# A change to a kernel

A Trainium2 kernel in raw Bass. Each change is traced through the code before it is run; then its result is given, and at the end why.

## The inputs

From the reference program:

~~~python
kernel_name = 'mk_adaln_d1_jaxref_r8_0240f4'
_drawn_inputs = setup_inputs
def setup_inputs(seed: int=0):
    np.random.seed(seed)
    _w = jnp.asarray
    def _L0_attn_setup():
        import jax, jax.numpy as jnp
        import numpy as np
        N_LAYER = 12
        N_HEAD = 16
        N_EMBD = 128
        key = jax.random.key(seed)
        k0, k1, k2 = jax.random.split(key, 3)
        B, T, C = (4, 256, N_EMBD)
        inputs_embeds = jax.random.normal(k0, (B, T, C), dtype=jnp.float32)
        Wqkv = jax.random.normal(k1, (N_LAYER, 3 * C, C), dtype=jnp.float32) * 0.0002
        bqkv = jnp.zeros((N_LAYER, 3 * C), dtype=jnp.float32)
        Wproj = jax.random.normal(k2, (N_LAYER, C, C), dtype=jnp.float32) * 0.0002
        bproj = jnp.zeros((N_LAYER, C), dtype=jnp.float32)
        return {'inputs_embeds': inputs_embeds, 'Wqkv': Wqkv, 'bqkv': bqkv, 'Wproj': Wproj, 'bproj': bproj}
    _L0_attn_in = _L0_attn_setup()
    def _L0_ffn_setup():
        import jax, jax.numpy as jnp
        import numpy as np
        TOP_K = 2
        EPS = 1e-09
        key = jax.random.key(seed)
        ks = jax.random.split(key, 6)
        B, T, D, H, E = (4, 256, 128, 256, 8)
        x = jax.random.normal(ks[0], (B, T, D), dtype=jnp.float32)
        Wg = jax.random.normal(ks[1], (E, D), dtype=jnp.float32) * 0.02
        W1 = jax.random.normal(ks[2], (E, 2 * H, D), dtype=jnp.float32) * 0.02
        b1 = jax.random.normal(ks[3], (E, 2 * H), dtype=jnp.float32) * 0.02
        Wo = jax.random.normal(ks[4], (D, H), dtype=jnp.float32) * 0.02
        bo = jax.random.normal(ks[5], (D,), dtype=jnp.float32) * 0.02
        return {'x': x, 'Wg': Wg, 'W1': W1, 'b1': b1, 'Wo': Wo, 'bo': bo}
    _L0_ffn_in = _L0_ffn_setup()
    _L0_c = _w((lambda *s: np.random.randn(*s).astype(np.float32) * 0.05)(8, 128))
    _L0_wmod = _w((lambda *s: np.random.randn(*s).astype(np.float32) * 0.05)(128, 6 * 128) * 128 ** (-0.5))
    _d = {'L0_attn_inputs_embeds': _L0_attn_in['inputs_embeds'], 'L0_attn_Wqkv': _L0_attn_in['Wqkv'], 'L0_attn_bqkv': _L0_attn_in['bqkv'], 'L0_attn_Wproj': _L0_attn_in['Wproj'], 'L0_attn_bproj': _L0_attn_in['bproj'], 'L0_ffn_Wg': _L0_ffn_in['Wg'], 'L0_ffn_W1': _L0_ffn_in['W1'], 'L0_ffn_b1': _L0_ffn_in['b1'], 'L0_ffn_Wo': _L0_ffn_in['Wo'], 'L0_ffn_bo': _L0_ffn_in['bo'], 'L0_c': _L0_c, 'L0_wmod': _L0_wmod}
    _x0 = _d['L0_attn_inputs_embeds']
    _d['L0_attn_inputs_embeds'] = jax.random.normal(jax.random.fold_in(jax.random.key(seed), 1), (8, 256, 128), dtype=_x0.dtype)
    del _x0
    return _d
def setup_inputs(seed=0):
    import zlib
    import numpy as np
    out = dict(_drawn_inputs(seed))
    spreads = {'L0_attn_bqkv': (0.0, 0.8), 'L0_attn_bproj': (0.0, 0.1)}
    factors = {'L0_attn_Wqkv': 8.0,
     'L0_attn_Wproj': 8.0,
     'L0_ffn_Wg': 8.0,
     'L0_ffn_W1': 8.0,
     'L0_ffn_b1': 23.559,
     'L0_ffn_Wo': 8.0,
     'L0_ffn_bo': 26.937}
    for name, (base, spread) in spreads.items():
        noise = np.random.default_rng([zlib.crc32(name.encode()), seed]).standard_normal(out[name].shape)
        drawn = base * np.exp(spread * noise) if base else spread * noise
        out[name] = jnp.asarray(drawn.astype(out[name].dtype))
    for name, factor in factors.items():
        out[name] = (out[name] * factor).astype(out[name].dtype)
    return out
~~~

## The kernel

This version passes the check below. Parts that the changes do not touch are left out, as marked.

~~~python
from contextlib import ExitStack
import numpy as np
import concourse.bass as bass
from concourse import mybir
P = 128
ALU = mybir.AluOpType
ACT = mybir.ActivationFunctionType
AX = mybir.AxisListType
F32 = mybir.dt.float32
F32R = mybir.dt.float32r
LN_EPS = 1e-5
TOPK_EPS = 1e-9
N_HEAD = 16
MIN_GATE = 0.25
def adaln_attention_moe(nc, x, w_layer, b_kv, wg_t, w1_t, b1_t, wo_t, bo_row, c_t, wmod, consts, sel, out):
    NTOK, C = x.shape
    L = w_layer.shape[0]
    E = wg_t.shape[1]
    H1 = w1_t.shape[2]
    HID = H1 // 2
    NJ = HID // P
    B = c_t.shape[1]
    NT = NTOK // P
    TPB = NT // B
    NP = B // 2
    TPP = 2 * TPB
    CH = TPP * P
    assert C == P and CH == 512 and NJ == 2 and L % 2 == 0 and L > 2
    with ExitStack() as ctx:
        def sb(name, shape, dt=F32):
            return ctx.enter_context(nc.sbuf_tensor(name, shape, dt))
        def sem(name):
            return ctx.enter_context(nc.semaphore(name))
        def f32(ap):
            return ap.bitcast(F32)
        bank = ctx.enter_context(nc.psum_tensor("bank", [P, NP, 512], F32))
        half = ctx.enter_context(nc.psum_tensor("half", [P, NP, 512], F32))
        spread_banks, out_bank, back_bank = half[:, 0:2], half[:, 2, :], half[:, 3, :]
        last_out, last_back = (half[:, 2, :], half[:, 0, :]), (half[:, 3, :], half[:, 1, :])
        FRONT, REAR = range(0, NP // 2), range(NP // 2, NP)
# ... lines 41 to 46 left out
        x_sb = sb("x_sb", [P, NT, P])
        c_sb = sb("c_sb", [P, B])
# ... lines 49 to 56 left out
        WCOLS = 4 * P
        w_raw = sb("w_raw", [P, 2, WCOLS + 2])
        bkv_raw = sb("bkv_raw", [P, 2, 2 * P])
        w_hi = sb("w_hi", [P, 2, WCOLS], F32R)
        w_lo = sb("w_lo", [P, 2, WCOLS], F32R)
        bkv = sb("bkv", [P, 2, 2 * P])
        inv_c, b_one = sb("inv_c", [P, 2]), sb("b_one", [P, 2])
        b_mean = sb("b_mean", [P, 2, 2])
        sig_c = sb("sig_c", [P, B])
        silu_c = sb("silu_c", [P, B])
# ... lines 67 to 73 left out
        rstd = sb("rstd", [P, NT])
        mean_rstd = sb("mean_rstd", [P, NT])
        shift = sb("shift", [P, NT])
# ... lines 77 to 100 left out
        comb_r = sb("comb_r", [P, NT, E], F32R)
        comb_t = sb("comb_t", [2 * E, NTOK], F32R)
        kv_flat = kv[:].rearrange("p q b n -> p (q b n)")
        x_flat = x_sb[:].rearrange("p t c -> p (t c)")
        sig = kv_flat[:, 0:2 * CH].rearrange("p (s c) -> p s c", s=2)
        ff_t = kv_flat[:, 2 * CH:3 * CH]
        g = x_flat[:, 0:NJ * CH].rearrange("p (j c) -> p j c", j=NJ)
        acc = gv[:].rearrange("p q n -> p (q n)").rearrange("p (j c) -> p j c", j=NJ)
        gm = [m[:].rearrange("p t c -> p (t c)")[:, k * CH * NJ:(k + 1) * CH * NJ]
              .rearrange("p (j c) -> p j c", j=NJ) for m in (w, w_t) for k in range(2)]
        names = """w_in bkv_in w_ready out_ready out_stored consts_built rstd_done mean_rstd_done shift_done
            w_split w1_round w1_ready mv_done eps_done small_in sel_ready w1_in t_ready gm_ready wo_done
            acc_step mv2_done eps2_done rstd2_done shift2_done h_hi_ready h_split_rear w_done wt_mm
            mod_copied gram_mm t_hi_ready wt_copied gram_copied kv_done q_done kv_ready q_ready gv_done
            gv_ready m_done m_ready s_done s_hi_ready s_ready t_done wmod_in silu_done mod_mm const_in
            tg_t_ready tg_mm tg_ready attn_mm z2_dve z2_act h_mm h_ready logit_mm comb_mm sig_ready b_done
            g_ready a_done cb_done ff_ready back_done h_split comb_split comb_copied c_in silu_sig t_made
            t_grown below_top gate_exp mod_step stats_done x1_ready stats2_done logit_copied gate_step""".split()
        S = {n: sem(n) for n in names}
        block = ctx.enter_context(nc.Block())
        def count(layer, p):
            return layer * NP + (p + 1)
        def first_chunk(n):
            return isinstance(n, int) and n == 0
        def chunk(n, size):
            return slice(n * size, (n + 1) * size) if isinstance(n, int) else bass.ds(n * size, size)
        x_in = [sem(f"x_in{p}") for p in range(NP)]
        @block.sync
        def _(sp):
            def load_x(p):
                sp.dma_start(x_sb[:, p * TPP:(p + 1) * TPP, :],
                             x[p * CH:(p + 1) * CH].rearrange("(t p) c -> p t c", p=P)).then_inc(x_in[p], 16)
            def load_layer(layer, slot):
                sp.dma_start(w_raw[:, slot, :], w_layer[layer]).then_inc(S["w_in"], 16)
                sp.dma_start(bkv_raw[:, slot, :], b_kv[layer].partition_broadcast(P)).then_inc(S["bkv_in"], 16)
            load_x(0)
            load_x(1)
            load_layer(0, 0)
            load_x(2)
            load_x(3)
            sp.wait_ge(S["w_in"], 16)
            sp.wait_ge(S["bkv_in"], 16)
            load_layer(1, 1)
            with sp.Fori(0, L // 2 - 1) as i:
                for slot in range(2):
                    prepared = sp.snap(i * 2 + (slot + 1))
                    landed = sp.snap(i * 32 + 16 * (slot + 2))
                    sp.wait_ge(x_in[0], 16)
                    sp.wait_ge(S["w_ready"], prepared)
                    sp.wait_ge(S["w_in"], landed)
                    sp.wait_ge(S["bkv_in"], landed)
                    load_layer(i * 2 + (slot + 2), slot)
            out_v = out.rearrange("(n t p) c -> n p t c", t=TPP, p=P)
            for n in range(NP - 1):
                sp.wait_ge(S["out_ready"], n + 1)
                sp.dma_start(out_v[n], x1[:, n * TPP:(n + 1) * TPP, :]).then_inc(S["out_stored"], 16)
            for b in range(2):
                sp.wait_ge(S["out_ready"], NP + b)
                tiles = slice((NP - 1) * TPP + b * TPB, (NP - 1) * TPP + (b + 1) * TPB)
                sp.dma_start(out_v[NP - 1][:, b * TPB:(b + 1) * TPB, :], x1[:, tiles, :]
                             ).then_inc(S["out_stored"], 16)
            sp.wait_ge(S["out_stored"], 16 * (NP + 1))
        @block.gpsimd
        def _(pool):
            nc.gpsimd.memset(neg_half[:], -0.5)
            nc.gpsimd.memset(inv_c[:], 1.0 / P).then_inc(S["consts_built"], 1)
            pool.wait_ge(S["consts_built"], 1)
            def make_rstd(p, mv_sem, eps_sem, rstd_sem):
                tiles = slice(p * TPP, (p + 1) * TPP)
                pool.wait_ge(S[mv_sem], (p + 1) * TPP)
                nc.gpsimd.tensor_scalar(var_eps[:, tiles], mean_var[:, tiles, 1], LN_EPS, None,
                                        ALU.add).then_inc(S[eps_sem], 1)
                pool.wait_ge(S[eps_sem], p + 1)
                nc.gpsimd.tensor_tensor(rstd[:, tiles], var_eps[:, tiles], neg_half[:, 0:TPP],
                                        ALU.pow).then_inc(S[rstd_sem], 1)
            def make_shift(p):
                tiles = slice(p * TPP, (p + 1) * TPP)
                pool.wait_ge(S["rstd_done"], p + 1)
                nc.gpsimd.tensor_tensor(mean_rstd[:, tiles], mean_var[:, tiles, 0], rstd[:, tiles],
                                        ALU.mult).then_inc(S["mean_rstd_done"], 1)
                pool.wait_ge(S["mean_rstd_done"], p + 1)
                nc.gpsimd.tensor_scalar(shift[:, tiles], mean_rstd[:, tiles], -1.0, 1.0,
                                        ALU.mult, ALU.add).then_inc(S["shift_done"], 1)
            def prepare(layer, slot, expert=None):
                pool.wait_ge(S["w_in"], layer * 16 + 16)
                pool.wait_ge(S["bkv_in"], layer * 16 + 16)
                nc.gpsimd.tensor_tensor(b_mean[:, slot, :], w_raw[:, slot, WCOLS:WCOLS + 2], inv_c[:], ALU.mult)
                nc.gpsimd.tensor_scalar(bkv[:, slot, :], bkv_raw[:, slot, :], 1.0 / P, None, ALU.mult)
                nc.gpsimd.tensor_copy(w_hi[:, slot, :], w_raw[:, slot, 0:WCOLS]).then_inc(S["w_split"], 1)
                pool.wait_ge(S["w_split"], layer + 1)
                nc.gpsimd.tensor_tensor(w_lo[:, slot, :], w_raw[:, slot, 0:WCOLS], f32(w_hi[:, slot, :]),
                                        ALU.subtract).then_inc(S["w_ready"], 1)
                if expert is not None:
                    of = bass.ds(expert, 1)
                    nc.gpsimd.tensor_copy(w1_hi[:, of, :], w1_sb[:, of, :]).then_inc(S["w1_round"], 1)
                    pool.wait_ge(S["w1_round"], expert + 1)
                    nc.gpsimd.tensor_tensor(b_one[:], inv_c[:], inv_c[:], ALU.mult)
                    nc.gpsimd.tensor_tensor(w1_lo[:, of, :], w1_sb[:, of, :], f32(w1_hi[:, of, :]),
                                            ALU.subtract).then_inc(S["w1_ready"], 1)
            make_rstd(0, "mv_done", "eps_done", "rstd_done")
            make_shift(0)
            make_rstd(1, "mv_done", "eps_done", "rstd_done")
            make_shift(1)
            prepare(0, 0)
            for p in REAR:
                make_rstd(p, "mv_done", "eps_done", "rstd_done")
                make_shift(p)
            prepare(1, 1)
            pool.wait_ge(S["small_in"], 80)
            nc.gpsimd.tensor_copy(sel_r[:], sel_raw[:].rearrange("k (e p) -> k e p", e=E)
                                  ).then_inc(S["sel_ready"], 1)
            pool.wait_ge(S["w1_in"], 16)
            with pool.Fori(0, E // 2) as i:
                for slot in range(2):
                    pool.wait_ge(S["t_ready"], (i * 2 + (slot + 2)) * NP)
                    prepare(i * 2 + (slot + 2), slot, expert=i * 2 + slot)
            for layer in range(E + 2, L):
                pool.wait_ge(S["t_ready"], layer * NP)
                prepare(layer, layer % 2)
            def add_expert(n, e):
                pool.wait_ge(S["gm_ready"], n * E + (e + 1))
                if e == 1:
                    if not first_chunk(n):
                        pool.wait_ge(S["wo_done"], n)
                    nc.gpsimd.tensor_tensor(acc, gm[0], gm[1], ALU.add).then_inc(S["acc_step"], 1)
                else:
                    pool.wait_ge(S["acc_step"], n * (E - 1) + (e - 1))
                    nc.gpsimd.tensor_tensor(acc, acc, gm[e % 4], ALU.add).then_inc(S["acc_step"], 1)
            def minus_mean(p):
                make_rstd(p, "mv2_done", "eps2_done", "rstd2_done")
                tiles = slice(p * TPP, (p + 1) * TPP)
                pool.wait_ge(S["rstd2_done"], p + 1)
                nc.gpsimd.tensor_tensor(mean_rstd[:, tiles], mean_var[:, tiles, 0], rstd[:, tiles],
                                        ALU.mult).then_inc(S["mean_rstd_done"], 1)
                pool.wait_ge(S["mean_rstd_done"], NP + (p + 1))
                nc.gpsimd.tensor_scalar(shift[:, tiles], mean_rstd[:, tiles], -1.0, None,
                                        ALU.mult).then_inc(S["shift2_done"], 1)
            def rest_h(p):
                pool.wait_ge(S["h_hi_ready"], p + 1)
                toks = slice(p * CH, (p + 1) * CH)
                nc.gpsimd.tensor_tensor(h_lo[:, toks], h_t[:, toks], f32(h_hi[:, toks]),
                                        ALU.subtract).then_inc(S["h_split_rear"], 1)
            for p in FRONT:
                minus_mean(p)
# ... lines 245 to 255 left out
            def chunk_tail(n):
                for e in range(3, E):
                    add_expert(n, e)
            def next_head(n):
                for e in range(1, 3):
                    add_expert(n, e)
# ... lines 262 to 267 left out
        @block.tensor
        def _(pe):
            def split_mm(dst, a_hi, a_lo, b_hi, b_lo):
                nc.tensor.matmul(dst, a_hi, b_hi, start=True, stop=False)
                nc.tensor.matmul(dst, a_hi, b_lo, start=False, stop=False)
                return nc.tensor.matmul(dst, a_lo, b_hi, start=False, stop=True)
            def turn_tiles(dst, tiles):
                for t, tile in enumerate(tiles):
                    last = nc.tensor.transpose(dst[:, t * P:(t + 1) * P], tile, ident)
                return last
            def moments(pairs):
                for p in pairs:
                    pe.wait_ge(S["w_done"], (p + 1) * TPP)
                    turn_tiles(bank[:, p], [w[:, p * TPP + t, :] for t in range(TPP)]).then_inc(S["wt_mm"], 1)
                    if p == 0:
                        pe.wait_ge(S["mod_copied"], 1)
                    for b in range(2):
                        for t in range(TPB):
                            tile = w[:, p * TPP + b * TPB + t, :]
                            last = nc.tensor.matmul(half[:, p, b * P:(b + 1) * P], tile, tile,
                                                    start=(t == 0), stop=(t == TPB - 1))
                    last.then_inc(S["gram_mm"], 1)
            WQ, WKV, WP = slice(0, P), slice(P, 3 * P), slice(3 * P, 4 * P)
            def make_kvq(pairs, layer, slot, first=False):
                if pairs is FRONT:
                    pe.wait_ge(S["w_ready"], layer + 1)
                for p in pairs:
                    pe.wait_ge(S["t_hi_ready"], count(layer, p))
                    if first:
                        pe.wait_ge(S["wt_copied"], p + 1)
                        pe.wait_ge(S["gram_copied"], p + 1)
                    outs = [bank[:, p, b * 2 * P:(b + 1) * 2 * P] for b in range(2)]
                    for b in range(2):
                        hi = t_hi[:, p, b * P:(b + 1) * P]
                        nc.tensor.matmul(outs[b], hi, w_hi[:, slot, WKV], start=(b == 0), stop=False,
                                         skip_group_check=True)
                        nc.tensor.matmul(outs[b], hi, w_lo[:, slot, WKV], start=False, stop=False,
                                         skip_group_check=True)
                    q = half[:, p, 0:2 * P]
                    nc.tensor.matmul(q, w_hi[:, slot, WQ], t_hi[:, p, :], start=True, stop=False)
                    nc.tensor.matmul(q, w_lo[:, slot, WQ], t_hi[:, p, :], start=False, stop=False)
                    pe.wait_ge(S["t_ready"], count(layer, p))
                    for b in range(2):
                        last = nc.tensor.matmul(outs[b], t_lo[:, p, b * P:(b + 1) * P], w_hi[:, slot, WKV],
                                                start=False, stop=(b == 1), skip_group_check=True)
                    last.then_inc(S["kv_done"], 1)
                    nc.tensor.matmul(q, w_hi[:, slot, WQ], t_lo[:, p, :], start=False,
                                     stop=True).then_inc(S["q_done"], 1)
            def make_gv(pairs, layer):
                for p in pairs:
                    pe.wait_ge(S["kv_ready"], count(layer, p))
                    pe.wait_ge(S["q_ready"], count(layer, p))
                    for b in range(2):
                        last = nc.tensor.matmul(half[:, p, (2 + b) * P:(3 + b) * P], gram[:, 2 * p + b, :],
                                                kv[:, p, b, P:2 * P], start=True, stop=True)
                    last.then_inc(S["gv_done"], 1)
            def make_m(pairs, layer):
                for p in pairs:
                    pe.wait_ge(S["gv_ready"], count(layer, p))
                    for b in range(2):
                        last = nc.tensor.matmul(bank[:, p, b * P:(b + 1) * P], kv[:, p, b, 0:P],
                                                gv[:, p, b * P:(b + 1) * P], start=True, stop=True)
                    last.then_inc(S["m_done"], 1)
            def make_s(pairs, layer):
                for p in pairs:
                    pe.wait_ge(S["m_ready"], count(layer, p))
                    for b in range(2):
                        tb = slice(b * P, (b + 1) * P)
                        last = nc.tensor.matmul(bank[:, p, (2 + b) * P:(3 + b) * P], m_heads[:, p, tb],
                                                q_t[:, p, tb], start=True, stop=True)
                    last.then_inc(S["s_done"], 1)
            def make_t(pairs, layer, slot):
                for p in pairs:
                    pe.wait_ge(S["s_hi_ready"], count(layer, p))
                    grown = half[:, p, 0:2 * P]
                    nc.tensor.matmul(grown, w_hi[:, slot, WP], s_hi[:, p, :], start=True, stop=False)
                    nc.tensor.matmul(grown, w_lo[:, slot, WP], s_hi[:, p, :], start=False, stop=False)
                    pe.wait_ge(S["s_ready"], count(layer, p))
                    nc.tensor.matmul(grown, w_hi[:, slot, WP], s_lo[:, p, :], start=False,
                                     stop=True).then_inc(S["t_done"], 1)
# ... lines 348 to 355 left out
                make_gv(REAR, layer)
                make_t(FRONT, layer, slot)
                make_m(REAR, layer)
            pe.wait_ge(S["wmod_in"], 16)
            pe.wait_ge(S["silu_done"], 1)
            for j in range(6):
                last = nc.tensor.matmul(half[:, 0, j * B:(j + 1) * B], wmod_sb[:, j * P:(j + 1) * P], silu_c[:],
                                        start=True, stop=True)
            last.then_inc(S["mod_mm"], 1)
            pe.wait_ge(S["const_in"], 16)
            moments(FRONT)
            make_kvq(FRONT, 0, 0, first=True)
            make_gv(FRONT, 0)
            make_m(FRONT, 0)
            moments(REAR)
            make_s(FRONT, 0)
            make_kvq(REAR, 0, 0, first=True)
            make_t(FRONT, 0, 0)
            make_gv(REAR, 0)
            make_m(REAR, 0)
            with pe.Fori(0, L // 2 - 1) as i:
                for slot in (1, 0):
                    layer_step(i * 2 + (2 - slot), slot)
            layer_step(L - 1, 1)
            def turn_gain(pairs):
                for p in pairs:
                    pe.wait_ge(S["tg_t_ready"], p + 1)
                    turn_tiles(half[:, p], [tg_t[:, 2 * p + b, :] for b in range(2)]).then_inc(S["tg_mm"], 1)
            def attend(pairs):
                for p in pairs:
                    pe.wait_ge(S["tg_ready"], p + 1)
                    for t in range(TPP):
                        last = nc.tensor.matmul(half[:, p, t * P:(t + 1) * P], w_t[:, p * TPP + t, :],
                                                tg[:, 2 * p + t // TPB, :], start=True, stop=True)
                    last.then_inc(S["attn_mm"], 1)
            def turn_z(p):
                if p == 1:
                    pe.wait_ge(S["z2_dve"], TPP)
                else:
                    pe.wait_ge(S["z2_act"], TPP * (1 if p == 0 else p))
                turn_tiles(half[:, p], [z[:, p * TPP + t, :] for t in range(TPP)]).then_inc(S["h_mm"], 1)
            def logits(p):
                pe.wait_ge(S["h_ready"], 2 * (p + 1))
                for t in range(TPP):
                    tile = p * TPP + t
                    last = nc.tensor.matmul(half[:, p, t * E:(t + 1) * E], h_t[:, tile * P:(tile + 1) * P],
                                            wg_sb[:], start=True, stop=True)
                last.then_inc(S["logit_mm"], 1)
            def turn_weights(pairs):
                for p in pairs:
                    turn_tiles(half[0:2 * E, p], [comb[:, p * TPP + t, :] for t in range(TPP)]
                               ).then_inc(S["comb_mm"], 1)
# ... lines 408 to 421 left out
            def spread(n, e):
                nc.tensor.matmul(spread_banks[:, e % 2, :], sel_r[:, e, :], comb_t[:, chunk(n, CH)],
                                 start=True, stop=True).then_inc(S["cb_done"], 1)
            def project(n):
                pe.wait_ge(S["acc_step"], n * (E - 1) + (E - 1))
                for j in range(NJ):
                    nc.tensor.matmul(out_bank, wo_sb[:, j, :], acc[:, j, :], start=(j == 0), stop=False)
                nc.tensor.matmul(out_bank, bo_sb[:], f32(comb_t[:, chunk(n, CH)]), start=False,
                                 stop=True).then_inc(S["wo_done"], 1)
            def back(n):
                pe.wait_ge(S["ff_ready"], n * 2 + 2)
                turn_tiles(back_bank, [ff_t[:, t * P:(t + 1) * P] for t in range(TPP)]
                           ).then_inc(S["back_done"], 1)
# ... lines 435 to 474 left out
            for e in range(3, E):
                hidden(1, e)
                spread(1, e)
                if e == 5:
                    pe.wait_ge(S["comb_split"], 2)
                    pe.wait_ge(S["out_ready"], 1)
                    turn_weights(REAR)
            pe.wait_ge(S["h_split_rear"], 2)
            pe.wait_ge(S["comb_copied"], NP)
            for e in range(2):
# ... lines 485 to 504 left out
            n = NP - 1
            pe.wait_ge(S["acc_step"], n * (E - 1) + (E - 2))
            pe.wait_ge(S["gm_ready"], n * E + (E - 1))
            for b in range(2):
# ... lines 509 to 525 left out
        def _(act):
            act.dma_start(c_sb[:], c_t).then_inc(S["c_in"], 16)
            act.dma_start(wmod_sb[:], wmod).then_inc(S["wmod_in"], 16)
            act.dma_start(const_sb[:], consts).then_inc(S["const_in"], 16)
            act.wait_ge(S["c_in"], 16)
            nc.scalar.activation(sig_c[:], c_sb[:], ACT.Sigmoid).then_inc(S["silu_sig"], 1)
            act.dma_start(wg_sb[:], wg_t).then_inc(S["small_in"], 16)
            act.dma_start(b1_sb[:], b1_t).then_inc(S["small_in"], 16)
            act.dma_start(wo_sb[:], wo_t).then_inc(S["small_in"], 16)
            act.dma_start(bo_sb[:], bo_row.partition_broadcast(2 * E)).then_inc(S["small_in"], 16)
            act.dma_start(sel_raw[:], sel).then_inc(S["small_in"], 16)
            act.dma_start(w1_sb[:], w1_t.rearrange("e c h -> c e h")).then_inc(S["w1_in"], 16)
            def tokens(pairs):
                for p in pairs:
                    act.wait_ge(S["shift_done"], p + 1)
                    for t in range(p * TPP, (p + 1) * TPP):
                        nc.scalar.activation(w[:, t, :], x_sb[:, t, :], ACT.Identity, bias=shift[:, t:t + 1],
                                             scale=rstd[:, t:t + 1]).then_inc(S["w_done"], 1)
            def copy_wt(pairs):
                for p in pairs:
                    act.wait_ge(S["wt_mm"], p + 1)
                    nc.scalar.activation(w_t[:, p * TPP:(p + 1) * TPP, :],
                                         bank[:, p, :].rearrange("p (t c) -> p t c", t=TPP),
                                         ACT.Copy).then_inc(S["wt_copied"], 1)
            def first_t_hi(pairs):
                for p in pairs:
                    act.wait_ge(S["t_made"], 2 * (p + 1))
                    nc.scalar.activation(t_hi[:, p, :], t_whole[:, p, :], ACT.Copy).then_inc(S["t_hi_ready"], 1)
            def copy_q(pairs, layer, slot):
                for p in pairs:
                    act.wait_ge(S["q_done"], count(layer, p))
                    nc.scalar.activation(q_t[:, p, :], half[:, p, 0:2 * P], ACT.Identity,
                                         bias=b_mean[:, slot, 0:1]).then_inc(S["q_ready"], 1)
            def copy_gv(pairs, layer):
                for p in pairs:
                    act.wait_ge(S["gv_done"], count(layer, p))
                    nc.scalar.activation(gv[:, p, :], half[:, p, 2 * P:4 * P], ACT.Copy).then_inc(S["gv_ready"], 1)
            def round_s(pairs, layer):
                for p in pairs:
                    act.wait_ge(S["s_done"], count(layer, p))
                    nc.scalar.activation(s_hi[:, p, :], bank[:, p, 2 * P:4 * P],
                                         ACT.Copy).then_inc(S["s_hi_ready"], 1)
            def round_t(pairs, layer):
                for p in pairs:
                    act.wait_ge(S["t_grown"], count(layer, p))
                    nc.scalar.activation(t_hi[:, p, :], t_whole[:, p, :], ACT.Copy).then_inc(S["t_hi_ready"], 1)
            def normalise(p):
                act.wait_ge(S["shift2_done"], p + 1)
                for t in range(p * TPP, (p + 1) * TPP):
                    nc.scalar.activation(z[:, t, :], x1[:, t, :], ACT.Identity, bias=shift[:, t:t + 1],
                                         scale=rstd[:, t:t + 1]).then_inc(S["z2_act"], 1)
            def gain_t(pairs):
                for p in pairs:
                    act.wait_ge(S["t_grown"], count(L - 1, p))
                    for b in range(2 * p, 2 * p + 2):
                        last = nc.scalar.activation(tg_t[:, b, :], t_first[:, b, :], ACT.Copy,
                                                    scale=gates[:, 0, b:b + 1])
                    last.then_inc(S["tg_t_ready"], 1)
            def layer_step(layer, slot, last=False):
                copy_q(FRONT, layer, slot)
                round_s(REAR, layer - 1)
                copy_gv(FRONT, layer)
                round_t(REAR, layer - 1)
                copy_q(REAR, layer, slot)
                round_s(FRONT, layer)
                copy_gv(REAR, layer)
                if not last:
                    round_t(FRONT, layer)
            tokens(FRONT)
            first_t_hi(FRONT)
            copy_wt(FRONT)
            copy_q(FRONT, 0, 0)
            copy_gv(FRONT, 0)
            tokens(REAR)
            first_t_hi(REAR)
            copy_wt(REAR)
            round_s(FRONT, 0)
            copy_q(REAR, 0, 0)
            round_t(FRONT, 0)
            copy_gv(REAR, 0)
            with act.Fori(0, L // 2 - 1) as i:
                for slot in (1, 0):
                    layer_step(i * 2 + (2 - slot), slot)
            layer_step(L - 1, 1, last=True)
            def copy_gain(pairs):
                for p in pairs:
                    act.wait_ge(S["tg_mm"], p + 1)
                    nc.scalar.activation(tg[:, 2 * p:2 * p + 2, :],
                                         half[:, p, 0:2 * P].rearrange("p (b c) -> p b c", b=2),
                                         ACT.Copy).then_inc(S["tg_ready"], 1)
            def modulate(p):
                act.wait_ge(S["h_mm"], p + 1)
                for b in range(2):
                    i_b = 2 * p + b
                    toks = slice(i_b * TPB * P, (i_b + 1) * TPB * P)
                    nc.scalar.activation(h_t[:, toks], half[:, p, b * TPB * P:(b + 1) * TPB * P], ACT.Identity,
                                         bias=mod[:, 3, i_b:i_b + 1],
                                         scale=one_cb[:, i_b:i_b + 1]).then_inc(S["h_ready"], 1)
                act.wait_ge(S["h_ready"], 2 * (p + 1))
                nc.scalar.activation(h_hi[:, p * CH:(p + 1) * CH], h_t[:, p * CH:(p + 1) * CH],
                                     ACT.Copy).then_inc(S["h_hi_ready"], 1)
            def exponentials(k, pairs):
                tiles = slice(pairs[0] * TPP, (pairs[-1] + 1) * TPP)
                act.wait_ge(S["below_top"], k + 1)
                nc.scalar.activation(work[:, 1, tiles], work[:, 0, tiles], ACT.Exp).then_inc(S["gate_exp"], 1)
            def sigmoids(n, e):
                for j in range(NJ):
                    u = e * NJ + j
                    slot = u % 2
                    act.wait_ge(S["b_done"], n * (E * NJ) + (u + 1))
                    if not (first_chunk(n) and u < 2):
                        act.wait_ge(S["g_ready"], n * (E * NJ) + (u - 1))
                    nc.scalar.activation(sig[:, slot, :], bank[:, 2 * slot, :], ACT.Sigmoid,
                                         bias=b1_sb[:, e, NJ + j:NJ + j + 1]).then_inc(S["sig_ready"], 1)
            def gate_out(n):
                act.wait_ge(S["wo_done"], n + 1)
                for b in range(2):
                    batch = n * 2 + b
                    col = gates[:, 1, batch:batch + 1] if isinstance(n, int) else gates[:, 1, bass.ds(batch, 1)]
                    nc.scalar.activation(ff_t[:, b * TPB * P:(b + 1) * TPB * P],
                                         out_bank[:, b * TPB * P:(b + 1) * TPB * P], ACT.Identity,
                                         scale=col).then_inc(S["ff_ready"], 1)
            gain_t(FRONT)
            round_s(REAR, L - 1)
# ... lines 650 to 682 left out
                    sigmoids(i + 1, e)
                gate_out(i)
                sigmoids(i + 1, 2)
            for e in range(3, E):
                sigmoids(NP - 1, e)
            for b in range(2):
                act.wait_ge(S["wo_done"], NP + b)
                batch = 2 * (NP - 1) + b
                nc.scalar.activation(ff_t[:, b * 2 * P:(b + 1) * 2 * P], last_out[b][:, 0:2 * P], ACT.Identity,
                                     scale=gates[:, 1, batch:batch + 1]).then_inc(S["ff_ready"], 1)
        @block.vector
        def _(dve):
            dve.wait_ge(S["c_in"], 16)
            dve.wait_ge(S["silu_sig"], 1)
            nc.vector.tensor_tensor(silu_c[:], c_sb[:], sig_c[:], ALU.mult).then_inc(S["silu_done"], 1)
            def statistics(src, p, stats_sem, mv_sem):
                for t in range(p * TPP, (p + 1) * TPP):
                    nc.vector.bn_stats(stats[:, t, :], src[:, t, :]).then_inc(S[stats_sem], 1)
                for t in range(p * TPP, (p + 1) * TPP):
                    dve.wait_ge(S[stats_sem], t + 1)
                    nc.vector.bn_aggr(mean_var[:, t, :], stats[:, t, :]).then_inc(S[mv_sem], 1)
            def modulation():
                dve.wait_ge(S["mod_mm"], 1)
                nc.vector.tensor_copy(mod[:], half[:, 0, 0:6 * B].rearrange("p (j b) -> p j b", b=B)
                                      ).then_inc(S["mod_copied"], 1)
                dve.wait_ge(S["mod_copied"], 1)
                nc.vector.tensor_scalar(one_ca[:], mod[:, 1, :], 1.0, None, ALU.add).then_inc(S["mod_step"], 1)
                nc.vector.tensor_scalar(sa_mean[:], mod[:, 0, :], 1.0 / P, None, ALU.mult).then_inc(S["mod_step"], 1)
                nc.vector.tensor_scalar(one_cb[:], mod[:, 4, :], 1.0, None, ALU.add)
                g2 = mod[:, 2:6:3, :]
                nc.vector.tensor_scalar(sign2[:], g2, 0.0, -0.5, ALU.is_ge, ALU.add)
                nc.vector.tensor_scalar(negated[:], g2, -1.0, None, ALU.mult).then_inc(S["mod_step"], 1)
                dve.wait_ge(S["mod_step"], 3)
                nc.vector.tensor_tensor(size2[:], g2, negated[:], ALU.max).then_inc(S["mod_step"], 1)
                dve.wait_ge(S["mod_step"], 4)
                nc.vector.tensor_scalar(negated[:], size2[:], MIN_GATE, 2.0, ALU.max,
                                        ALU.mult).then_inc(S["mod_step"], 1)
                dve.wait_ge(S["mod_step"], 5)
                nc.vector.tensor_tensor(gates[:], sign2[:], negated[:], ALU.mult)
            def first_t(pairs):
                for b in range(2 * pairs[0], 2 * pairs[-1] + 2):
                    nc.vector.tensor_scalar(t_first[:, b, :], center, one_ca[:, b:b + 1], sa_mean[:, b:b + 1],
                                            ALU.mult, ALU.add).then_inc(S["t_made"], 1)
            def copy_gram(pairs):
                for p in pairs:
                    dve.wait_ge(S["gram_mm"], p + 1)
                    nc.vector.tensor_copy(gram[:, 2 * p:2 * p + 2, :],
                                          half[:, p, 0:2 * P].rearrange("p (b c) -> p b c", b=2)
                                          ).then_inc(S["gram_copied"], 1)
            def first_t_lo(pairs):
                for p in pairs:
                    dve.wait_ge(S["t_hi_ready"], p + 1)
                    nc.vector.tensor_tensor(t_lo[:, p, :], t_whole[:, p, :], f32(t_hi[:, p, :]),
                                            ALU.subtract).then_inc(S["t_ready"], 1)
            mask_pair = head_mask[:, None, :].broadcast_to([P, 2, P])
            def copy_kv(pairs, layer, slot):
                bias = bkv[:, slot, None, :].broadcast_to([P, 2, 2 * P])
                if pairs is FRONT:
                    dve.wait_ge(S["w_ready"], layer + 1)
                for p in pairs:
                    dve.wait_ge(S["kv_done"], count(layer, p))
                    nc.vector.tensor_tensor(kv[:, p], bank[:, p, :].rearrange("p (b n) -> p b n", b=2), bias,
                                            ALU.add).then_inc(S["kv_ready"], 1)
            def mask_m(pairs, layer):
                for p in pairs:
                    dve.wait_ge(S["m_done"], count(layer, p))
                    nc.vector.tensor_tensor(m_heads[:, p, :].rearrange("p (b n) -> p b n", b=2),
                                            bank[:, p, 0:2 * P].rearrange("p (b n) -> p b n", b=2), mask_pair,
                                            ALU.mult).then_inc(S["m_ready"], 1)
            def rest_s(pairs, layer):
                for p in pairs:
                    dve.wait_ge(S["s_hi_ready"], count(layer, p))
                    nc.vector.tensor_tensor(s_lo[:, p, :], bank[:, p, 2 * P:4 * P], f32(s_hi[:, p, :]),
                                            ALU.subtract).then_inc(S["s_ready"], 1)
            def grow_t(pairs, layer, slot):
                for p in pairs:
                    dve.wait_ge(S["t_done"], count(layer, p))
                    nc.vector.scalar_tensor_tensor(out=t_whole[:, p, :], in0=half[:, p, 0:2 * P],
                                                   scalar=b_mean[:, slot, 1:2], in1=t_whole[:, p, :],
                                                   op0=ALU.add, op1=ALU.add).then_inc(S["t_grown"], 1)
            def rest_t(pairs, layer):
                for p in pairs:
                    dve.wait_ge(S["t_hi_ready"], count(layer, p) + NP)
                    nc.vector.tensor_tensor(t_lo[:, p, :], t_whole[:, p, :], f32(t_hi[:, p, :]),
                                            ALU.subtract).then_inc(S["t_ready"], 1)
            def layer_step(layer, slot, last=False):
                copy_kv(FRONT, layer, slot)
                rest_s(REAR, layer - 1)
                grow_t(REAR, layer - 1, 1 - slot)
                rest_t(REAR, layer - 1)
                mask_m(FRONT, layer)
                copy_kv(REAR, layer, slot)
                rest_s(FRONT, layer)
                grow_t(FRONT, layer, slot)
                if not last:
                    rest_t(FRONT, layer)
                mask_m(REAR, layer)
            dve.wait_ge(x_in[0], 16)
            statistics(x_sb, 0, "stats_done", "mv_done")
            dve.wait_ge(x_in[1], 16)
            statistics(x_sb, 1, "stats_done", "mv_done")
            modulation()
            dve.wait_ge(S["const_in"], 16)
            first_t(FRONT)
            copy_gram([0])
            first_t_lo([0])
            copy_gram([1])
            first_t_lo([1])
            copy_kv(FRONT, 0, 0)
            dve.wait_ge(x_in[2], 16)
            statistics(x_sb, 2, "stats_done", "mv_done")
            mask_m(FRONT, 0)
            dve.wait_ge(x_in[3], 16)
            statistics(x_sb, 3, "stats_done", "mv_done")
            first_t(REAR)
            rest_s(FRONT, 0)
            copy_gram(REAR)
            first_t_lo(REAR)
            copy_kv(REAR, 0, 0)
            grow_t(FRONT, 0, 0)
            rest_t(FRONT, 0)
            mask_m(REAR, 0)
            with dve.Fori(0, L // 2 - 1) as i:
                for slot in (1, 0):
                    layer_step(i * 2 + (2 - slot), slot)
            layer_step(L - 1, 1, last=True)
            rest_s(REAR, L - 1)
            def new_tokens(p):
                dve.wait_ge(S["attn_mm"], p + 1)
                nc.vector.tensor_tensor(x1[:, p * TPP:(p + 1) * TPP, :],
                                        half[:, p, :].rearrange("p (t c) -> p t c", t=TPP),
                                        x_sb[:, p * TPP:(p + 1) * TPP, :], ALU.add).then_inc(S["x1_ready"], 1)
                dve.wait_ge(S["x1_ready"], p + 1)
                statistics(x1, p, "stats2_done", "mv2_done")
            def normalise(p):
                dve.wait_ge(S["rstd2_done"], p + 1)
                for t in range(p * TPP, (p + 1) * TPP):
                    nc.vector.tensor_scalar(z[:, t, :], x1[:, t, :], mean_var[:, t, 0:1], rstd[:, t:t + 1],
                                            ALU.subtract, ALU.mult).then_inc(S["z2_dve"], 1)
            def rest_h(p):
                dve.wait_ge(S["h_hi_ready"], p + 1)
                toks = slice(p * CH, (p + 1) * CH)
                nc.vector.tensor_tensor(h_lo[:, toks], h_t[:, toks], f32(h_hi[:, toks]),
                                        ALU.subtract).then_inc(S["h_split"], 1)
            def copy_logits(p):
                dve.wait_ge(S["logit_mm"], p + 1)
                nc.vector.tensor_copy(score[:, p * TPP:(p + 1) * TPP, :],
                                      half[:, p, 0:TPP * E].rearrange("p (t e) -> p t e", e=E)
                                      ).then_inc(S["logit_copied"], 1)
            step = [0]
            def done(ins):
                step[0] += 1
                ins.then_inc(S["gate_step"], 1)
                dve.wait_ge(S["gate_step"], step[0])
            class Router:
                def __init__(self, pairs):
                    self.pairs = pairs
                    self.tiles = slice(pairs[0] * TPP, (pairs[-1] + 1) * TPP)
                    self.shape = [P, len(pairs) * TPP, E]
                    self.top, self.total, self.place, self.second, self.two, self.inv = (
                        small[:, k, self.tiles] for k in range(6))
                    self.below, self.score, self.is1, self.is2, self.rest = (
                        work[:, k, self.tiles] for k in range(5))
                    self.logit = score[:, self.tiles]
                    self.ranks = rank[:, None, :].broadcast_to(self.shape)
                def spread(self, column):
                    return column[:, :, None].broadcast_to(self.shape)
                def first_place(self, below, where):
                    done(nc.vector.scalar_tensor_tensor(out=where, in0=below, scalar=0.0, in1=self.ranks,
                                                        op0=ALU.is_ge, op1=ALU.mult))
                    done(nc.vector.tensor_reduce(self.place, where, AX.X, ALU.max))
                    done(nc.vector.tensor_tensor(where, where, self.spread(self.place), ALU.is_equal))
                def find_first(self):
                    dve.wait_ge(S["logit_copied"], self.pairs[-1] + 1)
                    done(nc.vector.tensor_reduce(self.top, self.logit, AX.X, ALU.max))
                    nc.vector.tensor_tensor(self.below, self.logit, self.spread(self.top),
                                            ALU.subtract).then_inc(S["below_top"], 1)
                    dve.wait_ge(S["below_top"], 1 if self.pairs is FRONT else 2)
                    self.first_place(self.below, self.is1)
                def find_second(self):
                    done(nc.vector.scalar_tensor_tensor(out=self.rest, in0=self.is1, scalar=-3e38,
                                                        in1=self.logit, op0=ALU.mult, op1=ALU.add))
                    done(nc.vector.tensor_reduce(self.second, self.rest, AX.X, ALU.max))
                    done(nc.vector.tensor_tensor(self.rest, self.rest, self.spread(self.second), ALU.subtract))
                    self.first_place(self.rest, self.is2)
                def weigh(self, k):
# ... lines 869 to 879 left out
                    nc.vector.tensor_tensor(comb[:, self.tiles, E:2 * E], self.is1, f32(comb_r[:, self.tiles]),
                                            ALU.subtract).then_inc(S["comb_split"], 1)
            def copy_weights(pairs):
                for p in pairs:
                    dve.wait_ge(S["comb_mm"], p + 1)
                    nc.vector.tensor_copy(comb_t[:, p * CH:(p + 1) * CH], half[0:2 * E, p, :]
                                          ).then_inc(S["comb_copied"], 1)
# ... lines 887 to 905 left out
            def finish(n):
                dve.wait_ge(S["back_done"], n + 1)
                tiles = chunk(n, TPP)
                nc.vector.tensor_tensor(x1[:, tiles, :], back_bank.rearrange("p (t c) -> p t c", t=TPP),
                                        x1[:, tiles, :], ALU.add).then_inc(S["out_ready"], 1)
# ... lines 911 to 964 left out
def kernel(L0_attn_inputs_embeds, L0_attn_Wqkv, L0_attn_bqkv, L0_attn_Wproj, L0_attn_bproj, L0_ffn_Wg, L0_ffn_W1,
# ... lines 966 to 990 left out
    args = [nc.dram_tensor(name, a.shape, mybir.dt.from_np(a.dtype), kind="ExternalInput").ap()
            for name, a in arrays.items()]
    out = nc.dram_tensor("out", arrays["x"].shape, F32, kind="ExternalOutput").ap()
# ... lines 994 to 997 left out
~~~

## The check

Each version is built for the chip and then run in the instruction-level simulator with its race detector on. The run must end, and the outputs must be finite and agree with the reference within bounds. A version can fail by a data race, a semaphore race, a deadlock, NaN or inf, wrong values, a read of memory that it has not written, or a refusal by the build. The simulator fills memory that was never written with NaN and refuses most reads of bytes that still belong to an earlier tile.

## Change 1, to the kernel above

~~~diff
--- before.py
+++ after.py
@@ -110,7 +110,7 @@
               .rearrange("p (j c) -> p j c", j=NJ) for m in (w, w_t) for k in range(2)]
         names = """w_in bkv_in w_ready out_ready out_stored consts_built rstd_done mean_rstd_done shift_done
             w_split w1_round w1_ready mv_done eps_done small_in sel_ready w1_in t_ready gm_ready wo_done
-            acc_step mv2_done eps2_done rstd2_done shift2_done h_hi_ready h_split_rear w_done wt_mm
+            acc_step mv2_done eps2_done rstd2_done shift2_done h_hi_ready h_split_rear w_act w_dve bias_ready wt_mm
             mod_copied gram_mm t_hi_ready wt_copied gram_copied kv_done q_done kv_ready q_ready gv_done
             gv_ready m_done m_ready s_done s_hi_ready s_ready t_done wmod_in silu_done mod_mm const_in
             tg_t_ready tg_mm tg_ready attn_mm z2_dve z2_act h_mm h_ready logit_mm comb_mm sig_ready b_done
@@ -181,15 +181,17 @@
                 pool.wait_ge(S["mean_rstd_done"], p + 1)
                 nc.gpsimd.tensor_scalar(shift[:, tiles], mean_rstd[:, tiles], -1.0, 1.0,
                                         ALU.mult, ALU.add).then_inc(S["shift_done"], 1)
+            def low_weights(layer, slot):
+                pool.wait_ge(S["w_split"], layer + 1)
+                nc.gpsimd.tensor_tensor(w_lo[:, slot, :], w_raw[:, slot, 0:WCOLS], f32(w_hi[:, slot, :]),
+                                        ALU.subtract).then_inc(S["w_ready"], 1)
             def prepare(layer, slot, expert=None):
                 pool.wait_ge(S["w_in"], layer * 16 + 16)
                 pool.wait_ge(S["bkv_in"], layer * 16 + 16)
                 nc.gpsimd.tensor_tensor(b_mean[:, slot, :], w_raw[:, slot, WCOLS:WCOLS + 2], inv_c[:], ALU.mult)
                 nc.gpsimd.tensor_scalar(bkv[:, slot, :], bkv_raw[:, slot, :], 1.0 / P, None, ALU.mult)
                 nc.gpsimd.tensor_copy(w_hi[:, slot, :], w_raw[:, slot, 0:WCOLS]).then_inc(S["w_split"], 1)
-                pool.wait_ge(S["w_split"], layer + 1)
-                nc.gpsimd.tensor_tensor(w_lo[:, slot, :], w_raw[:, slot, 0:WCOLS], f32(w_hi[:, slot, :]),
-                                        ALU.subtract).then_inc(S["w_ready"], 1)
+                low_weights(layer, slot)
                 if expert is not None:
                     of = bass.ds(expert, 1)
                     nc.gpsimd.tensor_copy(w1_hi[:, of, :], w1_sb[:, of, :]).then_inc(S["w1_round"], 1)
@@ -201,7 +203,7 @@
             make_shift(0)
             make_rstd(1, "mv_done", "eps_done", "rstd_done")
             make_shift(1)
-            prepare(0, 0)
+            low_weights(0, 0)
             for p in REAR:
                 make_rstd(p, "mv_done", "eps_done", "rstd_done")
                 make_shift(p)
@@ -277,7 +279,7 @@
                 return last
             def moments(pairs):
                 for p in pairs:
-                    pe.wait_ge(S["w_done"], (p + 1) * TPP)
+                    pe.wait_ge(S["w_dve" if p % 2 else "w_act"], (p // 2 + 1) * TPP)
                     turn_tiles(bank[:, p], [w[:, p * TPP + t, :] for t in range(TPP)]).then_inc(S["wt_mm"], 1)
                     if p == 0:
                         pe.wait_ge(S["mod_copied"], 1)
@@ -365,9 +367,10 @@
             pe.wait_ge(S["const_in"], 16)
             moments(FRONT)
             make_kvq(FRONT, 0, 0, first=True)
+            moments([2])
             make_gv(FRONT, 0)
+            moments([3])
             make_m(FRONT, 0)
-            moments(REAR)
             make_s(FRONT, 0)
             make_kvq(REAR, 0, 0, first=True)
             make_t(FRONT, 0, 0)
@@ -535,12 +538,11 @@
             act.dma_start(bo_sb[:], bo_row.partition_broadcast(2 * E)).then_inc(S["small_in"], 16)
             act.dma_start(sel_raw[:], sel).then_inc(S["small_in"], 16)
             act.dma_start(w1_sb[:], w1_t.rearrange("e c h -> c e h")).then_inc(S["w1_in"], 16)
-            def tokens(pairs):
-                for p in pairs:
-                    act.wait_ge(S["shift_done"], p + 1)
-                    for t in range(p * TPP, (p + 1) * TPP):
-                        nc.scalar.activation(w[:, t, :], x_sb[:, t, :], ACT.Identity, bias=shift[:, t:t + 1],
-                                             scale=rstd[:, t:t + 1]).then_inc(S["w_done"], 1)
+            def tokens(p):
+                act.wait_ge(S["shift_done"], p + 1)
+                for t in range(p * TPP, (p + 1) * TPP):
+                    nc.scalar.activation(w[:, t, :], x_sb[:, t, :], ACT.Identity, bias=shift[:, t:t + 1],
+                                         scale=rstd[:, t:t + 1]).then_inc(S["w_act"], 1)
             def copy_wt(pairs):
                 for p in pairs:
                     act.wait_ge(S["wt_mm"], p + 1)
@@ -591,12 +593,17 @@
                 copy_gv(REAR, layer)
                 if not last:
                     round_t(FRONT, layer)
-            tokens(FRONT)
-            first_t_hi(FRONT)
-            copy_wt(FRONT)
+            tokens(0)
+            act.wait_ge(S["w_in"], 16)
+            nc.scalar.activation(w_hi[:, 0, :], w_raw[:, 0, 0:WCOLS], ACT.Copy).then_inc(S["w_split"], 1)
+            first_t_hi([0])
+            copy_wt([0])
+            first_t_hi([1])
+            copy_wt([1])
+            tokens(2)
+            act.wait_ge(S["bias_ready"], 1)
             copy_q(FRONT, 0, 0)
             copy_gv(FRONT, 0)
-            tokens(REAR)
             first_t_hi(REAR)
             copy_wt(REAR)
             round_s(FRONT, 0)
@@ -692,9 +699,6 @@
                                      scale=gates[:, 1, batch:batch + 1]).then_inc(S["ff_ready"], 1)
         @block.vector
         def _(dve):
-            dve.wait_ge(S["c_in"], 16)
-            dve.wait_ge(S["silu_sig"], 1)
-            nc.vector.tensor_tensor(silu_c[:], c_sb[:], sig_c[:], ALU.mult).then_inc(S["silu_done"], 1)
             def statistics(src, p, stats_sem, mv_sem):
                 for t in range(p * TPP, (p + 1) * TPP):
                     nc.vector.bn_stats(stats[:, t, :], src[:, t, :]).then_inc(S[stats_sem], 1)
@@ -777,24 +781,40 @@
                 if not last:
                     rest_t(FRONT, layer)
                 mask_m(REAR, layer)
+            def tokens(p):
+                dve.wait_ge(S["shift_done"], p + 1)
+                for t in range(p * TPP, (p + 1) * TPP):
+                    nc.vector.tensor_scalar(w[:, t, :], x_sb[:, t, :], rstd[:, t:t + 1], shift[:, t:t + 1],
+                                            ALU.mult, ALU.add).then_inc(S["w_dve"], 1)
             dve.wait_ge(x_in[0], 16)
             statistics(x_sb, 0, "stats_done", "mv_done")
+            dve.wait_ge(S["c_in"], 16)
+            dve.wait_ge(S["silu_sig"], 1)
+            nc.vector.tensor_tensor(silu_c[:], c_sb[:], sig_c[:], ALU.mult).then_inc(S["silu_done"], 1)
             dve.wait_ge(x_in[1], 16)
             statistics(x_sb, 1, "stats_done", "mv_done")
             modulation()
+            tokens(1)
             dve.wait_ge(S["const_in"], 16)
             first_t(FRONT)
+            dve.wait_ge(S["w_in"], 16)
+            dve.wait_ge(S["bkv_in"], 16)
+            nc.vector.tensor_scalar(b_mean[:, 0, :], w_raw[:, 0, WCOLS:WCOLS + 2], 1.0 / P, None, ALU.mult)
+            nc.vector.tensor_scalar(bkv[:, 0, :], bkv_raw[:, 0, :], 1.0 / P, None,
+                                    ALU.mult).then_inc(S["bias_ready"], 1)
+            dve.wait_ge(x_in[2], 16)
+            statistics(x_sb, 2, "stats_done", "mv_done")
             copy_gram([0])
             first_t_lo([0])
             copy_gram([1])
             first_t_lo([1])
-            copy_kv(FRONT, 0, 0)
-            dve.wait_ge(x_in[2], 16)
-            statistics(x_sb, 2, "stats_done", "mv_done")
-            mask_m(FRONT, 0)
             dve.wait_ge(x_in[3], 16)
             statistics(x_sb, 3, "stats_done", "mv_done")
+            dve.wait_ge(S["bias_ready"], 1)
+            copy_kv(FRONT, 0, 0)
             first_t(REAR)
+            tokens(3)
+            mask_m(FRONT, 0)
             rest_s(FRONT, 0)
             copy_gram(REAR)
             first_t_lo(REAR)
~~~

### Trace

1. The hunks in order.
- Names: `w_done` is replaced by `w_act w_dve bias_ready`.
- Pool: `low_weights` is factored out of `prepare`, and `prepare(0, 0)` becomes `low_weights(0, 0)`. That touches `w_hi`, `w_lo`, `b_mean` and `bkv` slot 0, plus `w_split` and `w_ready`.
- PE: `moments` waits on `w_act` or `w_dve`. `moments([2])` and `moments([3])` move earlier, around `make_gv(FRONT, 0)` (banks `bank`/`half` 2 and 3).
- ACT: `tokens(p)` now serves pairs 0 and 2 only. ACT writes `w_hi[:, 0, :]` with an increment of `w_split`, interleaves `first_t_hi` and `copy_wt`, and waits on `bias_ready`.
- DVE: the silu product moves after `statistics(x_sb, 0, ...)`. `tokens(1)` and `tokens(3)` are added. DVE writes `b_mean` and `bkv` slot 0. Statistics and `copy_kv(FRONT, 0, 0)` change order.

2. Token semaphores. ACT increments `w_act` 4 times for pair 0 and 4 for pair 2. DVE increments `w_dve` 4 times for pair 1 and 4 for pair 3. PE waits (p // 2 + 1) * 4: p=0 `w_act` 4, p=1 `w_dve` 4, p=2 `w_act` 8, p=3 `w_dve` 8. Each counter has one incrementing engine, and the values match the tiles read.

3. Operands of DVE `tokens`. `x * rstd + shift` equals the ACT form with `scale=rstd`, `bias=shift`. Both scalars are [P, 1] slices of fp32 buffers, which the Trainium skill's VectorE page allows as scalar operands sharing a dtype. `shift_done` at p+1 follows pool's wait on `rstd_done`, so both columns are written before the read. `x_sb` pair 1 follows `x_in[1]`, and pair 3 follows `x_in[3]`.

4. Does `w_split` have ordered increments? ACT raises it to 1. Pool waits for 1 in `low_weights(0, 0)`, and only later does `prepare(1, 1)` raise it to 2 and wait for 2. Layer 2 raises it to 3. The ACT increment therefore precedes every pool increment, and no wait can be met by the wrong one.
Pool's read of `w_raw[:, 0, 0:WCOLS]` is covered through ACT's `act.wait_ge(S["w_in"], 16)`. SP issues layer 1 only after its own waits for 16 on `w_in` and `bkv_in`, so a wait for 16 means that layer 0 has landed.
PE's read of `w_hi` slot 0 is behind `w_ready` 1, which follows `w_split` 1.

5. Is there a cycle in the start-up? Trace by hand.
- DVE: statistics 0, silu (`silu_sig` needs only DMA), statistics 1, modulation (`mod_mm` needs `silu_done`, already given), `tokens(1)` (`shift_done` 2 needs `mv_done` 8, given), `first_t(FRONT)` to `t_made` 4, bias, statistics 2 to `mv_done` 12.
- ACT: `tokens(0)`, `w_hi`, `first_t_hi([0])` at `t_made` 2, `copy_wt([0])`.
- PE: `moments(FRONT)` gives `wt_mm` 1 and 2, `gram_mm` 1 and 2.
- DVE: `copy_gram`, `first_t_lo` for pairs 0 and 1, giving `t_ready` 1 and 2. ACT supplies `t_hi_ready` 1 and 2.
- PE `make_kvq(FRONT)` finishes. `moments([2])` needs `w_act` 8 from ACT `tokens(2)`, which needs `shift_done` 3. Pool reaches that after `low_weights(0, 0)`, with `mv_done` 12 given.
- DVE statistics 3 needs only `x_in[3]`. Then `copy_kv(FRONT)` needs `w_ready` 1 and `kv_done` 2, both reachable without DVE. ACT `copy_q(FRONT)` gives `q_ready`.
- PE `make_gv(FRONT)` completes, and ACT copies `gv`. `moments([3])` needs `w_dve` 8. DVE runs `first_t(REAR)` and `tokens(3)` before `mask_m(FRONT, 0)`, and `shift_done` 4 needs `mv_done` 16, given. `make_m(FRONT)` follows, and `mask_m` is released.
No cycle appears, and the rest keeps its earlier order.

6. PSUM of the moved moments. `moments([2])` and `moments([3])` write `bank[:, 2]`, `half[:, 2]`, `bank[:, 3]`, `half[:, 3]`. In that stretch ACT and DVE touch banks 0 and 1, except for the reads of banks 2 and 3 that `wt_mm` and `gram_mm` gate. `make_kvq(REAR, 0, 0, first=True)` waits for `wt_copied` and `gram_copied` before overwriting them. No collision here.

7. Bias consumers. ACT `copy_q(FRONT, 0, 0)` reads `b_mean[:, 0, 0:1]` after `bias_ready` 1. DVE waits for the same before `copy_kv`, and `grow_t` comes later. The increment sits on the second DVE instruction, while `b_mean` is written by the first. The engine's queue is strict FIFO in the skill, and the `one_cb` write has a similar form, but the skill does not state completion order plainly. This stays a minor doubt.
Pool overwrites `b_mean` and `bkv` slot 0 in `prepare(2, 0)` after `t_ready` 8. DVE issues those increments well after the bias work, and `t_ready` 8 includes layer 1. No issue there.

8. What did the removed `prepare(0, 0)` protect besides its outputs? It read all of `w_raw[:, 0]` and `bkv_raw[:, 0]` on pool, before the `w_ready` increment. SP uses that increment as its permission to refill: for i=0, slot=0, `prepared` is 1 and `landed` is 32. SP waits for `x_in[0]` 16, `w_ready` 1, `w_in` 32, `bkv_in` 32, then runs `load_layer(2, 0)`. That writes `w_raw[:, 0, :]` (514 columns, the last two included) and `bkv_raw[:, 0, :]`.

9. Who reads those bytes now? ACT reads columns 0:WCOLS before `w_split` 1, and pool reads them for `w_lo` before `w_ready` 1. DVE reads `w_raw[:, 0, WCOLS:WCOLS + 2]` and `bkv_raw[:, 0, :]`, ending in `bias_ready` 1.
Does any path lead from the DVE reads to SP's refill? The only printed waits on `bias_ready` are ACT's before `copy_q(FRONT, 0, 0)` and DVE's own. `w_ready` 1 comes from `low_weights(0, 0)`, whose ancestors are pool's `make_shift(1)` (DVE statistics 1, before the bias reads) and ACT's `w_hi` copy (after `tokens(0)`). Neither follows the DVE bias instructions. `w_in` 32 and `bkv_in` 32 come from layer 1's DMAs, which wait only for layer 0 to land. `x_in[0]` is a load. No path exists.

10. Could a later wait cover it? For i=0, slot=1, SP waits for `w_ready` 2. That follows `prepare(1, 1)`, which follows `make_shift(3)` and `mv_done` 16, given by DVE after the bias reads. But it protects layer 3 into slot 1, and the layer 2 write into slot 0 has already been issued. DVE's `copy_kv` wait for `w_ready` 1 points the wrong way. DVE may still be inside `modulation`, `tokens(1)` or `first_t(FRONT)` when SP issues the refill. In practice the pool subtraction and DMA latency may let the read win in time, giving right values, but nothing enforces that.

11. Weighing. Counts, banks, deadlock and token arithmetic hold. The fault is a write-after-read pair on SBUF: DVE's reads of `bkv_raw` slot 0 and the two tail columns of `w_raw` slot 0, against the layer 2 DMA writes behind `w_ready` 1. It is unordered on every schedule, so the race detector should report it before wrong values could show. The doubt left is whether the detector reports a pair whose simulated times stay apart. The forecast is a data race.

Verdict before the run: it fails with a data race (chance of passing: 10 in 100).

### Result

The version failed with a data race.

~~~text
RaceCondition: Single-core race (core 0)
WRITE(w_raw) without proper synchronization with prior op READ(w_raw) which is DVE instruction #35, but this WRITE is only synchronized with DVE instructions through #17. The current op is SDMA packets on HWDGE queue of SP (qSPDynamicHW) engines 0,1,2,3,4,5,6,7,8,9,10,11,12,13,14,15 (#8 on engine 0).
Prior Instruction I-2164 : DVE TensorScalarPtr wait:S[bkv_in]>=16 out=[dt.float32@b_mean_set:[[4, 128], [1, 2]]] in=[dt.float32@w_raw_set+512:[[1028, 128], [1, 2]], 0.0078125] op0=AluOpType.mult reverse0=False op1=AluOpType.bypass reverse1=False apply_transpose=False is_tensor_scalar_addr=False is_scalar_tensor_tensor=False is_tensor_tensor_scan=False negate_second_output=False 
Current Instruction I-85 :  SP DMACopy out=[dt.float32@w_raw_set:[[1028, 128], [1, 514]], R64[SP_bcreg0_lo:SP_bcreg0_hi]] in=[dt.float32@w_layer_set:R[SP_tmp_83][[514, 128], [1, 514]], R64[SP_bcreg0_lo:SP_bcreg0_hi]] queue=qSPDynamicHW mode=Copy oob_is_err=True cce_op=AluOpType.bypass single_packet=False ant_dge_precooked=True  update:S[w_in]+=16
~~~

## Trying a fix

Step 9 found it. DVE #35 is the `b_mean` read of `w_raw` at column 512; #17 ends `statistics(x_sb, 1, ...)`, all that `w_ready` 1 covers. I-85 is SP's refill. SP must wait for `bias_ready`, which covers `bkv_raw` too, without delaying `low_weights`.

~~~diff
--- before.py
+++ after.py
@@ -142,4 +142,5 @@
             sp.wait_ge(S["bkv_in"], 16)
             load_layer(1, 1)
+            sp.wait_ge(S["bias_ready"], 1)
             with sp.Fori(0, L // 2 - 1) as i:
                 for slot in range(2):
~~~

The wait orders both DVE bias reads before every refill, since `bias_ready` rises on the second of them. Slot 1 is still read by pool before `w_ready` 2. All `x_sb` loads and layers 0 and 1 are issued before the new wait, and DVE needs nothing later from SP, so no cycle appears. The count is 1, raised once. The remaining risk is a second fault among the reordered start-up steps, hidden so far. Chance of passing: 88 in 100.

The patched version passed the check.

In this run the check found no second fault behind the race; the patched version was not run on a chip. The patch cures the fault and gives up only the layer 2 load's freedom to start before the bias work. The same wait on pool before `low_weights(0, 0)` would put both reads before `w_ready` 1 and so before the refill, so a wait on SP itself is not the only cure; that version was not run. "DVE needs nothing later from SP" holds only up to `bias_ready`: layer 2's `copy_kv` needs layer 2's load.

## Why change 1 failed

The deciding rule comes from the Trainium skill's architecture page: engines run in parallel and synchronize only through semaphores. Before the change pool itself read the bias bytes and then raised `w_ready`, so SP's wait covered those reads. A chip may therefore load layer 2's bias bytes before DVE reads layer 0's; no run on a chip shows how often.

The trace in hindsight. The forecast was right, and by the real cause. Steps 8 and 9 decided it: they asked what `w_ready` had protected and found no path from DVE's reads to SP's refill. Step 11's doubt whether the detector reports pairs apart in time is settled only in that it reported this pair; the message gives no times. Step 7's doubt about `bias_ready` sitting on the second DVE instruction is settled for the simulator only, since the patched version keeps that form. In step 5, "reachable without DVE" holds only for work that DVE has yet to do: `kv_done` 2 needs `t_ready` 2, which DVE has raised by then.

To carry over. When a read of a refilled buffer moves to another engine, list every wait that lets the refill start and check that one of them follows the moved read, because the old engine's semaphore no longer covers it unless that engine waits for the moved read first.
